# A change to a kernel

A Trainium2 kernel in raw Bass. Each change is traced through the code before it is run; then its result is given, and at the end why.

## The inputs

From the reference program:

~~~python
kernel_name = 'mk_hybrid_d1_jaxref_r4_aa5c6a'
~~~

The reference program's inputs, by name, type and shape:

~~~text
L0_attn_a_x: float32 [4, 1024, 256]
L0_attn_a_M_init: float32 [256, 256]
L0_attn_a_eta_w: float32 [256]
L0_attn_a_eta_b: float32 [1]
L0_attn_a_alpha_w: float32 [256]
L0_attn_a_alpha_b: float32 [1]
L0_attn_a_gate_w: float32 [256]
L0_attn_a_gate_b: float32 [1]
L0_attn_a_vg_w1: float32 [256, 256]
L0_attn_a_vg_w2: float32 [256, 256]
L0_attn_b_Wqkv: float32 [768, 256]
L0_attn_b_bqkv: float32 [768]
L0_attn_b_Wo: float32 [256, 256]
L0_attn_b_bo: float32 [256]
L0_ffn_gate_w: float32 [8, 256]
L0_ffn_w_gate: float32 [8, 256, 352]
L0_ffn_w_up: float32 [8, 256, 352]
L0_ffn_w_down: float32 [8, 352, 256]
L0_ffn_sw_gate: float32 [256, 352]
L0_ffn_sw_up: float32 [256, 352]
L0_ffn_sw_down: float32 [352, 256]
L0_ffn_shared_gate_w: float32 [1, 256]
~~~

## The kernel

This version passes the check below. Parts that the changes do not touch are left out, as marked.

~~~python
import concourse.bass as bass
from concourse import mybir
from contextlib import ExitStack
F32 = mybir.dt.float32
I32 = mybir.dt.int32
U32 = mybir.dt.uint32
BF16 = mybir.dt.bfloat16
ALU = mybir.AluOpType
ACT = mybir.ActivationFunctionType
AX = mybir.AxisListType
P = 128
B, S, D = 4, 1024, 256
# ... lines 13 to 15 left out
E, TOPK, I = 8, 2, 352
# ... lines 17 to 34 left out
def ffn_phase(nc, tag, X, stats, ident, ones, work, W, weights_loaded, xn_d, ys, store=None):
# ... lines 36 to 38 left out
    with ctx:
# ... lines 40 to 68 left out
        both = choices()
# ... lines 70 to 95 left out
        ps = [ctx.enter_context(nc.psum_tensor(f"{tag}_ps{i}", [P, 512], F32)) for i in range(8)]
# ... lines 97 to 136 left out
        def _(sp):
# ... lines 138 to 151 left out
            if store is not None:
                sp.wait_ge(store[1], 16 * NT // GS)
        @block.gpsimd
        def _(pool):
# ... lines 156 to 170 left out
            def fetch(j, u, free=None):
                if free is not None:
# ... lines 173 to 204 left out
            if store is not None:
# ... lines 206 to 210 left out
        def _(act):
# ... lines 212 to 215 left out
            with act.Fori(0, NT // 2) as tt:
                for u in range(2):
                    act.wait_ge(l_T, tt * 2 + (u + 1))
                    nc.scalar.copy(srcT[u][:, :, :].rearrange("p k t -> p (k t)"), ps[u][:, 0:D]).then_inc(l_srcT, 1)
# ... lines 220 to 222 left out
            def source_out(n, u):
                act.wait_ge(T_done, n + 1)
                nc.scalar.copy(srcT[u][:, :, :].rearrange("p k t -> p (k t)"), psT[:, 0:D]).then_inc(srcT_ready, 1)
# ... lines 226 to 228 left out
            def y_out(n, s, sent=None):
                act.wait_ge(d_done, n + 1)
                if sent is not None:
                    act.wait_ge(y_sent[(s - 2) % SRC], sent)
                nc.scalar.copy(yb[s % 2][:, :], psD[:, 0:D]).then_inc(y_ready, 1)
# ... lines 234 to 238 left out
            def step(n, n0, u, k, i=0):
# ... lines 240 to 242 left out
                before = n0 + u - 1
                if NA <= before and (k == "routed" or before < LAST):
                    j = before - NA
# ... lines 246 to 257 left out
        def _(dve):
# ... lines 259 to 345 left out
            def one_hots(i):
                c = slice(i * PIECE, (i + 1) * PIECE)
# ... lines 348 to 397 left out
            def combine(t, s, count):
# ... lines 399 to 408 left out
                if store is None:
                    for i in range(2):
                        nc.vector.bn_stats(stats[:, t + i, :], X[:, t + i, :])
            def step(n, n0, u, k, between=None):
# ... lines 413 to 418 left out
                if between is not None:
# ... lines 420 to 430 left out
            for n in range(NA):
                step(n, n, 0, "shared", finding.get(n, (lambda: one_hots(n - 4)) if 0 <= n - 4 < CH // PIECE else None))
# ... lines 433 to 445 left out
        def _(pe):
            def transpose_rows(bank, u):
                for k in range(KD):
                    last = nc.tensor.transpose(bank[:, k * P:(k + 1) * P], src[u][:, k * P:(k + 1) * P], ident[:, :])
# ... lines 450 to 491 left out
            def gate_up(n, u, e):
# ... lines 493 to 497 left out
                for half, (bank, done) in enumerate(((psG, g_done), (psU, u_done))):
                    for k in range(KD):
                        last = nc.tensor.matmul(bank[u][:, 0:I], srcT[u][:, k, :],
                                                W["gate_up"][:, k, e, half * I:(half + 1) * I],
# ... lines 502 to 510 left out
            def down(n, u, e, before):
                pe.wait_ge(hidT_ready, n + 1)
                if before == "shared":
                    pe.wait_ge(d_used, n)
                elif before == "routed":
                    pe.wait_ge(y_ready, n - NA)
                elif before == "late":
# ... lines 518 to 558 left out
HALVES = P // CHUNK
# ... lines 560 to 562 left out
def memory_phase(nc, tag, X, x_loaded, stats, ident, ones, work, m0T, w1T, w2T, weights_loaded, rates_w, rates_b, gate_w, gate_b, later_loads):
# ... lines 564 to 566 left out
    with ctx:
# ... lines 568 to 585 left out
        half = sb("half", [P, HALVES])
# ... lines 587 to 604 left out
        ps = [ctx.enter_context(nc.psum_tensor(f"{tag}_ps{i}", [P, 512], F32)) for i in range(8)]
        psO = [ps[0:2], ps[2:4]]; psU = ps[4:6]; psE = ps[6]; psF = ps[7]
# ... lines 607 to 626 left out
        def _(pool):
# ... lines 628 to 631 left out
            nc.gpsimd.memset(half[:, :], 0.0)
# ... lines 633 to 635 left out
            nc.gpsimd.memset(half[0:CHUNK, 0:1], 1.0 / CHUNK)
            nc.gpsimd.memset(half[CHUNK:P, 1:2], 1.0 / CHUNK)
# ... lines 638 to 652 left out
        def _(act):
            nc.scalar.preload_act_table(ACT.Sqrt)
            def scales(b):
                tiles = slice(b * TB, (b + 1) * TB)
# ... lines 657 to 660 left out
            def chunks_out(b, cc, u):
                act.wait_ge(T_done, cc * 2 + (b * TB + u + 1))
                for k in range(KD):
                    last = nc.scalar.copy(xT[:, k, bass.ds(cc * 4 + 2 * u, HALVES), b, 0:CHUNK],
# ... lines 665 to 690 left out
            def step(tq, v, first=False):
# ... lines 692 to 695 left out
                for o in range(KD):
                    act.wait_ge(o_done, t * KD + (o + 1))
                    nc.scalar.copy(y[q][:, o, :, c, :], psO[c][o][:, 0:B * XC].rearrange("p (b x) -> p b x", b=B)[:, :, 0:CHUNK]
# ... lines 699 to 703 left out
                nc.scalar.copy(Erow[0:ROWS, :], psE[0:ROWS, D:2 * D]).then_inc(Erow_ready, 1)
# ... lines 705 to 710 left out
        def _(dve):
# ... lines 712 to 714 left out
            def scales(b):
                tiles = slice(b * TB, (b + 1) * TB)
# ... lines 717 to 734 left out
                halves = half[:, None, :].to_broadcast([P, TB, HALVES])
# ... lines 736 to 816 left out
            def step(tq, v, no_result, first=False):
# ... lines 818 to 821 left out
                for o in range(KD):
                    out = psO[v % 2][o][:, 0:B * XC].rearrange("p (b c) -> p b c", b=B)
# ... lines 824 to 895 left out
        def _(pe):
# ... lines 897 to 941 left out
            def first_memory(t, v, o):
                for k in range(KD):
                    nc.tensor.matmul(psO[v % 2][o][:, 0:B * XC], m0T[:, k, o * P:(o + 1) * P],
# ... lines 945 to 953 left out
                                     start=(k == 0), stop=False, skip_group_check=True)
            def result_outputs(tq, v, i):
                q = 0 if v >= 2 else 1
                b = v % 2 * 2 + i
                pe.wait_ge(y_scaled, tq * 4 + (2 if v >= 2 else 0))
                for o in range(KD):
                    last = nc.tensor.matmul(psF[:, o * P:(o + 1) * P], y[q][:, o, b, :, :].rearrange("p c s -> p (c s)"),
                                            ident[:, :], start=False, stop=(o == KD - 1), skip_group_check=True)
                last.then_inc(f_done, 1)
            def step(tq, v, no_result, first=False, last_step=False):
                t = tq * 4 + v
                q, c = v // 2, v % 2
                if not first:
                    pe.wait_ge(Erow_ready, t)
                for o in range(KD):
                    nc.tensor.matmul(psO[v % 2][o][:, 0:B * XC], Erow[:, o * P:(o + 1) * P],
                                     G[:, t, :, :].rearrange("p b c -> p (b c)"), start=False, stop=True).then_inc(o_done, 1)
                if not last_step:
                    if not first:
                        pe.wait_ge(ye_ready, t)
                    first_memory(t + 1, v + 1, 0)
                pe.wait_ge(y_copied, t * KD + KD)
                if not first:
                    pe.wait_ge(n2_ready, t)
                for j in range(KD):
                    for o in range(KD):
                        last = nc.tensor.matmul(psU[j][:, 0:B * CHUNK], w1T[:, o, j * P:(j + 1) * P],
                                                y[q][:, o, :, c, :], start=(o == 0), stop=(o == KD - 1))
                    last.then_inc(u_done, 1)
                if not last_step:
                    first_memory(t + 1, v + 1, 1)
                if not no_result:
                    result_hidden(tq, v, 0)
                    result_outputs(tq, v, 0)
                pe.wait_ge(hs_ready, t * KD + KD)
                for o in range(KD):
                    for j in range(KD):
                        last = nc.tensor.matmul(psE[:, o * B:(o + 1) * B], w2s[:, j, o * P:(o + 1) * P], hs[:, j, :],
                                                start=(j == 0), stop=(j == KD - 1))
                last.then_inc(e_done, 1)
                if not no_result:
                    result_hidden(tq, v, 1)
                pe.wait_ge(ET_ready, t + 1)
                for o in range(KD):
                    last = nc.tensor.matmul(psE[0:ROWS, D + o * P:D + (o + 1) * P], ET[:, o, :, :].rearrange("p t b -> p (t b)"),
                                            ident[:, :], start=True, stop=True)
                last.then_inc(ER_done, 1)
                pe.wait_ge(prods_ready, t + 1)
                nc.tensor.matmul(psU[1][:, 256:256 + 2 * B], ones[:, :], prods[:, :, :].rearrange("p q b -> p (q b)"),
                                 start=True, stop=True).then_inc(pq_done, 1)
                if not no_result:
                    result_outputs(tq, v, 1)
            for o in range(KD):
                first_memory(0, 0, o)
            for v in range(4):
                step(0, v, v < 2, v == 0)
            with pe.Fori(1, NC // 4 - 1) as tq:
                for v in range(4):
                    step(tq, v, False)
            for v in range(4):
                step(NC // 4 - 1, v, False, False, v == 3)
            for v in range(2):
                for i in range(2):
                    result_hidden(NC // 4, v, i)
                    result_outputs(NC // 4, v, i)
HEADS, HD = 16, 16
GROUP = 4
NG = HEADS // GROUP
CT = 4
CW = CT * P
NCH = TOKENS // CW
QT = S // P
HALF = 512
Q_PARTS = [0, 0, 0, 1, 1, 2]
K_PARTS = [0, 1, 2, 0, 1, 0]
KROWS = len(Q_PARTS) * HD
MROWS = KROWS + 3
VC = HD + 1
UNITS = QT * GROUP
SLOTS = 2 * QT
# ... lines 1034 to 1039 stand in the diff
        self.ks = [sb(f"ks{g}", [MROWS, GROUP, S], BF16) for g in range(NG)]
        self.va = [sb(f"va{g}", [P, QT, GROUP * VC]) for g in range(NG)]
        self.mx = [sb(f"mx{v}", [P, UNITS]) for v in range(2)]
        self.mxr = sb("mxr", [P, QT * GROUP])
        self.zeros = sb("zeros", [P, QT * GROUP])
        self.mx3 = sb("mx3", [P, QT, GROUP, 3], BF16)
        self.mxT = [sb(f"mxT{v}", [GROUP * 3, S], BF16) for v in range(2)]
        self.loaded = [sem(f"loaded{g}") for g in range(NG)]
        self.v_loaded = [sem(f"v_loaded{g}") for g in range(NG)]
        self.unit_done = sem("unit_done")
        self.unit_used = sem("unit_used")
        self.mx_ready = sem("mx_ready")
        self.mxT_done = sem("mxT_done")
        self.mxT_ready = sem("mxT_ready")
        self.mx_rows = [sem(f"mx_rows{g}") for g in range(NG)]
        self.rows_ready = sem("rows_ready")
def following(b, g):
    return (b, g + 1) if g + 1 < NG else (b + 1, 0)
def before(b, g, n):
    return b * (NG * n) + g * n
def load_group(sp, a, b, g, qk_d, v_d):
    for dst, w, parts in ((a.qs, 0, Q_PARTS), (a.ks, 1, K_PARTS)):
        for i, part in enumerate(parts):
            sp.dma_start(dst[g][i * HD:(i + 1) * HD, :, :],
                         qk_d[w, part, b, g * GROUP * HD:(g + 1) * GROUP * HD, :]
                         .rearrange("(r d) t -> d r t", d=HD)).then_inc(a.loaded[g], 16)
    sp.dma_start(a.va[g][:, :, :], v_d[b, g, :, :, :]).then_inc(a.v_loaded[g], 16)
def by_columns(nc, out, stationary, moving):
    for j in range(0, P, 32):
        last = nc.tensor.matmul(out[j:j + 32, :], stationary[:, j:j + 32], moving, start=True, stop=True,
                                tile_position=(0, j), skip_group_check=True)
    return last
def maximum_products(nc, a, bank, g, v):
    q, r = divmod(v, GROUP)
    for h in range(2):
        product = by_columns(nc, bank[:, h, :], a.qs[g][0:KROWS, r, q * P:(q + 1) * P],
                             a.ks[g][0:KROWS, r, h * HALF:(h + 1) * HALF])
    return product
def maximum_reduction(nc, a, bank, g, v):
    return nc.vector.tensor_reduce(a.mx[g % 2][:, v:v + 1], bank[:, :, :].rearrange("p h k -> p (h k)"), AX.X, ALU.max)
def maximum_parts(nc, pool, a, g, found):
    pool.wait_ge(*found)
    mx = a.mx[g % 2]
    part = lambda i: a.mx3[:, :, :, i].rearrange("p q r -> p (q r)")
    nc.gpsimd.tensor_tensor(part(0), mx[:, :], a.zeros[:, :], ALU.add)
    pool.drain()
    nc.gpsimd.tensor_tensor(a.mxr[:, :], mx[:, :], part(0), ALU.subtract)
    pool.drain()
    nc.gpsimd.tensor_copy(part(1), a.mxr[:, :])
    pool.drain()
    nc.gpsimd.tensor_tensor(part(2), a.mxr[:, :], part(1), ALU.subtract).then_inc(a.mx_ready, 1)
def maxima_rows(nc, pe, a, bank, identb, b, g, v, bank_free):
    pe.wait_ge(a.mx_ready, before(b, g, 1) + 1)
    if bank_free is not None:
        pe.wait_ge(*bank_free)
    for q in range(QT // 2):
        last = nc.tensor.matmul(bank[0:GROUP * 3, q * P:(q + 1) * P],
                                a.mx3[:, v * (QT // 2) + q, :, :].rearrange("p r c -> p (r c)"),
                                identb[:, :], start=True, stop=True)
    last.then_inc(a.mxT_done, 1)
def maxima_out(nc, act, a, bank, b, g, v):
    act.wait_ge(a.mxT_done, before(b, g, 2) + (v + 1))
    nc.scalar.copy(a.mxT[g % 2][:, v * HALF:(v + 1) * HALF], bank[0:GROUP * 3, :]).then_inc(a.mxT_ready, 1)
def place_rows(sp, a, b, g):
    sp.wait_ge(a.mxT_ready, before(b, g, 2) + 2)
    for r in range(GROUP):
        sp.dma_start(a.qs[g][KROWS:MROWS, r, :], a.mxT[g % 2][r * 3:(r + 1) * 3, :]).then_inc(a.mx_rows[g], 16)
def attention_phase(nc, tag, X, stats, ident, identb, wqk, wv, bqk, bv, bo, weights_loaded, qk_d, v_d, O):
    ctx = ExitStack()
    sems = []
    ctx.callback(release, nc, sems)
    with ctx:
        sb = lambda n, s, d=F32: ctx.enter_context(nc.sbuf_tensor(f"{tag}_{n}", s, d))
        sem = lambda n: new_semaphore(nc, sems, f"{tag}_{n}")
        a = HandedOn(sb, sem)
        qkv_phase(nc, f"{tag}_qkv", X, stats, ident, identb, wqk, wv, bqk, bv, bo, weights_loaded, a, qk_d, v_d)
        scores_phase(nc, f"{tag}_scores", ident, identb, a, qk_d, v_d, O)
def qkv_phase(nc, tag, X, stats, ident, identb, wqk, wv, bqk, bv, bo, weights_loaded, a, qk_d, v_d):
    ctx = ExitStack()
    sems = []
    ctx.callback(release, nc, sems)
    with ctx:
# ... lines 1122 to 1129 left out
        vt = [[sb(f"vt{u}{j}", [P, HEADS, VC]) for j in range(CT)] for u in range(2)]
        ps = [ctx.enter_context(nc.psum_tensor(f"{tag}_ps{i}", [P, 512], F32)) for i in range(6)]
        psT, psQ, psV = ps[0:2], ps[2:4], ps[4:6]
        psS = ctx.enter_context(nc.psum_tensor(f"{tag}_psS", [P, 2, HALF], F32))
# ... lines 1134 to 1148 left out
        def _(sp):
            for c in range(NCH):
                u = c % 2
                b, half = divmod(c, NCH // B)
                for m in range(NM):
                    sp.wait_ge(lo_ready, c * NM + m + 1)
                    sp.dma_start(qk_d[m // KD, :, b, (m % KD) * P:(m % KD + 1) * P, half * CW:(half + 1) * CW]
                                 .rearrange("s p t -> p s t"), parts[u][m][:, :, :]).then_inc(parts_stored[u], 16)
                for j in range(CT):
                    sp.wait_ge(v_ready, c * CT + j + 1)
                    sp.dma_start(v_d[b, :, :, half * CT + j, :].rearrange("g p c -> p g c"),
                                 vt[u][j][:, :, :].rearrange("p (g h) c -> p g (h c)", g=NG)).then_inc(v_stored[u], 16)
# ... lines 1161 to 1166 left out
                if 1 <= c < 1 + NG:
# ... lines 1168 to 1172 left out
        def _(pool):
            nc.gpsimd.memset(a.zeros[:, :], 0.0).then_inc(a.rows_ready, 1)
            pool.wait_ge(a.rows_ready, 1)
            for g in range(NG):
# ... lines 1177 to 1190 left out
        def _(act):
# ... lines 1192 to 1194 left out
            def rows_out(c):
                act.wait_ge(T_done, c + 1)
                for k in range(KD):
                    last = nc.scalar.copy(xT[c % 2][:, k, :], psT[k][:, :])
# ... lines 1199 to 1203 left out
            def middle(c, m):
                act.wait_ge(rest_ready, c * NM + m + 1)
                nc.scalar.copy(parts[c % 2][m][:, 1, :], rest[m][:, :]).then_inc(mid_ready, 1)
# ... lines 1207 to 1222 left out
        def _(dve):
            nc.vector.memset(eps[:, :], EPS)
            for u in range(2):
                for j in range(CT):
                    nc.vector.memset(vt[u][j][:, :, HD:VC], 1.0)
# ... lines 1228 to 1273 left out
                last.then_inc(T_done, 1)
            def maxima(c, i):
                for g, v in early_maxima(c, i):
                    if v == 0:
                        pe.wait_ge(a.loaded[g], 16 * 2 * len(Q_PARTS))
                    if (g, v) != (0, 0):
                        pe.wait_ge(a.unit_used, g * UNITS + v)
                    maximum_products(nc, a, psS, g, v).then_inc(a.unit_done, 1)
            rows_in(0)
            pe.wait_ge(*weights_loaded)
            for c in range(NCH):
                u = c % 2
                pe.wait_ge(xT_ready, c + 1)
                for m in range(NM):
                    if c * NM + m >= 2:
                        pe.wait_ge(rest_ready, c * NM + m - 1)
                    for k in range(KD):
                        last = nc.tensor.matmul(psQ[m % 2][:, :], wqk[:, k, m * P:(m + 1) * P], xT[u][:, k, :],
                                                start=(k == 0), stop=(k == KD - 1))
                    last.then_inc(qk_done, 1)
                    maxima(c, m)
                if c == NCH - 1:
                    for v in range(2):
                        maxima_rows(nc, pe, a, psT[v], identb, 0, 0, v, None)
                if c + 1 < NCH:
                    rows_in(c + 1)
                for j in range(CT):
                    if c * CT + j >= 2:
                        pe.wait_ge(v_ready, c * CT + j - 1)
                    for k in range(KD):
                        last = nc.tensor.matmul(psV[j % 2][:, 0:D], xT[u][:, k, j * P:(j + 1) * P], wv[:, k, :],
                                                start=(k == 0), stop=(k == KD - 1))
                    last.then_inc(v_done, 1)
                    maxima(c, NM + j)
def taken_along(b, g, s):
    nb, ng = following(b, g)
    first = (s + LEAD) % SLOTS * SHARE
    if s >= SLOTS - LEAD:
        nb, ng = following(nb, ng)
    return nb, ng, range(first, first + SHARE) if in_range(nb, ng) else ()
def in_range(b, g):
    return not (isinstance(b, int) and b >= B)
MAX_T = (SLOTS - LEAD, SLOTS - LEAD + 1)
SUMS_T = (2, QT + 2)
def units_before(b, g, s):
    uses = lambda g, s: len(taken_along(b, g, s)[2]) + (s in SUMS_T)
    here = sum(uses(gg, x) for gg in range(g) for x in range(SLOTS)) + sum(uses(g, x) for x in range(s))
    return b * (NG * (UNITS + len(SUMS_T))) + here, here % 2
def exps_of(b, g):
    uses = []
    for s in range(SLOTS):
        uses += [(s, r) for r in range(GROUP)]
        if s in MAX_T and in_range(*following(b, g)):
            uses.append(MAX_T.index(s))
    return uses
def scores_phase(nc, tag, ident, identb, a, qk_d, v_d, O):
    ctx = ExitStack()
    sems = []
    ctx.callback(release, nc, sems)
    with ctx:
        sb = lambda n, s, d=F32: ctx.enter_context(nc.sbuf_tensor(f"{tag}_{n}", s, d))
        sem = lambda n: new_semaphore(nc, sems, f"{tag}_{n}")
        qs, ks, va, loaded, v_loaded = a.qs, a.ks, a.va, a.loaded, a.v_loaded
        mxT_ready, mx_rows = a.mxT_ready, a.mx_rows
        pt = [sb(f"pt{v}", [P, GROUP, HALF]) for v in range(2)]
        osb = [sb(f"osb{h}", [P, HALF]) for h in range(2)]
        rden = [sb(f"rden{h}", [P, QT // 2, GROUP]) for h in range(2)]
        psS = [ctx.enter_context(nc.psum_tensor(f"{tag}_psS{h}", [P, 2, HALF], F32)) for h in range(2)]
        psE = [ctx.enter_context(nc.psum_tensor(f"{tag}_psE{h}", [P, HALF], F32)) for h in range(E_BANKS)]
        psO = ctx.enter_context(nc.psum_tensor(f"{tag}_psO", [P, HALF], F32))
        psO_cleared = sem("psO_cleared")
        s_done = sem("s_done"); s_used = sem("s_used")
        e_done = sem("e_done"); p_ready = sem("p_ready"); pv_done = sem("pv_done")
        o_ready = sem("o_ready")
        EARLY = 4
        exps_before = lambda b, g, s, r: before(b, g, SLOTS * GROUP) + (s * GROUP + r)
        block = ctx.enter_context(nc.Block())
        @block.sync
        def _(sp):
            def group(b, g, last):
# ... lines 1354 to 1360 stand in the diff
                    group(b, g, False)
            for g in range(NG):
                group(B - 1, g, True)
        @block.gpsimd
        def _(pool):
            def parts(b, g):
                maximum_parts(nc, pool, a, following(b, g)[1], (s_used, units_before(b, g, SLOTS - LEAD)[0]))
            with pool.Fori(0, B - 1) as b:
                for g in range(NG):
                    parts(b, g)
            for g in range(NG - 1):
                parts(B - 1, g)
        @block.scalar
        def _(act):
            nc.scalar.preload_act_table(ACT.Exp)
            def exps(b, g, s, r, first=False):
# ... lines 1377 to 1398 stand in the diff
            slots(0, 0, range(EARLY), first=True)
            with act.Fori(0, B - 1) as b:
                for g in range(NG):
                    slots(b, g, range(EARLY, SLOTS))
                    slots(*following(b, g), range(EARLY))
            for g in range(NG):
# ... lines 1405 to 1411 stand in the diff
            def divide(b, g, h, use, bank):
                dve.wait_ge(s_done, use + 1)
                view = psS[bank][:, 0, :].rearrange("p (t r c) -> p t r c", r=GROUP, c=32)
                nc.vector.reciprocal(rden[h][:, :, :], view[:, :, :, HD])
                dve.drain()
                tiles = bass.ds(b * QT + h * (QT // 2), QT // 2)
                nc.vector.tensor_tensor(O[:, tiles, g * GROUP * HD:(g + 1) * GROUP * HD]
                                        .rearrange("p t (r c) -> p t r c", c=HD), view[:, :, :, 0:HD],
                                        rden[h][:, :, :, None].to_broadcast([P, QT // 2, GROUP, HD]),
                                        ALU.mult).then_inc(s_used, 1)
            def slots(b, g, which, first=False):
                for s in which:
                    use, bank = units_before(b, g, s)
                    nb, ng, which_max = taken_along(b, g, s)
                    for v in which_max:
                        dve.wait_ge(s_done, use + 1)
                        maximum_reduction(nc, a, psS[bank], ng, v).then_inc(s_used, 1)
                        use, bank = use + 1, 1 - bank
                    if s == SUMS_T[0] and not first:
                        divide(*(b, g - 1) if g else (b - 1, NG - 1), 1, use, bank)
                    elif s == SUMS_T[0]:
                        dve.wait_ge(s_done, use + 1)
                        dve.drain().then_inc(s_used, 1)
                    if s == SUMS_T[1]:
                        divide(b, g, 0, use, bank)
            slots(0, 0, range(EARLY), first=True)
            with dve.Fori(0, B - 1) as b:
                for g in range(NG):
                    slots(b, g, range(EARLY, SLOTS))
                    slots(*following(b, g), range(EARLY))
            for g in range(NG):
                slots(B - 1, g, range(EARLY, SLOTS))
                if g + 1 < NG:
                    slots(B - 1, g + 1, range(EARLY))
            use, bank = units_before(B - 1, NG - 1, SLOTS)
            divide(B - 1, NG - 1, 1, use, bank)
        @block.tensor
        def _(pe):
            def bank_of_exps(b, g, use, first=False):
                uses = exps_of(b, g)
                if use < E_BANKS:
                    if not first:
                        pe.wait_ge(p_ready, before(b, g, SLOTS * GROUP) + (use - E_BANKS + 1))
                elif isinstance(uses[use - E_BANKS], tuple):
                    pe.wait_ge(p_ready, exps_before(b, g, *uses[use - E_BANKS]) + 1)
                else:
                    pe.wait_ge(mxT_ready, before(*following(b, g), 2) + (uses[use - E_BANKS] + 1))
                return psE[use % E_BANKS]
            def scores(b, g, s, r, first=False):
                half, kt = divmod(s, QT)
# ... lines 1462 to 1477 stand in the diff
                if not (first and use < 2):
# ... lines 1479 to 1485 stand in the diff
                last.then_inc(s_done, 1)
            def slots(b, g, which, first=False, last=False):
                nb, ng = following(b, g)
                pb, pg = (b, g - 1) if g else (b - 1, NG - 1)
                for s in which:
                    use, bank = units_before(b, g, s)
                    mb, mg, units = taken_along(b, g, s)
                    if s == 0:
# ... lines 1494 to 1513 stand in the diff
                        pe.wait_ge(s_used, use - 1)
                        pe.drain().then_inc(s_done, 1)
                    if s == SUMS_T[1]:
                        sums_T(b, g, 0, use, bank)
                    if s in MAX_T and not last:
                        v = MAX_T.index(s)
                        maxima_rows(nc, pe, a, bank_of_exps(b, g, exps_of(b, g).index(v)), identb, nb, ng, v, None)
            pe.wait_ge(psO_cleared, 1)
            slots(0, 0, range(EARLY), first=True)
            with pe.Fori(0, B - 1) as b:
                for g in range(NG):
                    slots(b, g, range(EARLY, SLOTS))
                    slots(*following(b, g), range(EARLY))
            for g in range(NG):
# ... lines 1528 to 1534 stand in the diff
    ctx = ExitStack()
    sems = []
    ctx.callback(release, nc, sems)
    with ctx:
        sb = lambda n, s, d=F32: ctx.enter_context(nc.sbuf_tensor(f"{tag}_{n}", s, d))
        sem = lambda n: new_semaphore(nc, sems, f"{tag}_{n}")
        o = [sb(f"o{u}", [P, D]) for u in range(4)]
        oT = [sb(f"oT{u}", [P, KD, P]) for u in range(2)]
        psT = [ctx.enter_context(nc.psum_tensor(f"{tag}_psT{u}", [P, 512], F32)) for u in range(2)]
        psY = [ctx.enter_context(nc.psum_tensor(f"{tag}_psY{u}", [P, 512], F32)) for u in range(2)]
        o_copied = sem("o_copied"); T_done = sem("T_done"); oT_ready = sem("oT_ready"); y_done = sem("y_done"); y_used = sem("y_used")
        block = ctx.enter_context(nc.Block())
        @block.scalar
        def _(act):
            def rows_out(t, u):
                act.wait_ge(T_done, t + 1)
                nc.scalar.copy(oT[u % 2][:, :, :].rearrange("p k t -> p (k t)"), psT[u % 2][:, 0:D]).then_inc(oT_ready, 1)
            for u in range(4):
                nc.scalar.copy(o[u][:, :], O[:, u, :]).then_inc(o_copied, 1)
            with act.Fori(0, NT // 4 - 1) as tt:
                for u in range(4):
                    rows_out(tt * 4 + u, u)
                    nc.scalar.copy(o[u][:, :], O[:, tt * 4 + (u + 4), :]).then_inc(o_copied, 1)
            for u in range(4):
                rows_out(NT - 4 + u, u)
        @block.vector
        def _(dve):
            with dve.Fori(0, NT // 4) as tt:
                for u in range(4):
                    t = tt * 4 + u
                    dve.wait_ge(y_done, t + 1)
                    nc.vector.tensor_tensor(X[:, t, :], X[:, t, :], psY[u % 2][:, 0:D], ALU.add).then_inc(y_used, 1)
                    dve.wait_ge(y_used, t + 1)
                    nc.vector.bn_stats(stats[:, t, :], X[:, t, :])
        @block.tensor
        def _(pe):
            def transposes(t, u, first=False):
                pe.wait_ge(o_copied, t + 1)
                if not first:
                    pe.wait_ge(oT_ready, t - 1)
                for k in range(KD):
                    last = nc.tensor.transpose(psT[u % 2][:, k * P:(k + 1) * P], o[u][:, k * P:(k + 1) * P], ident[:, :])
                last.then_inc(T_done, 1)
            def product(t, u, first=False):
                pe.wait_ge(oT_ready, t + 1)
                if not first:
                    pe.wait_ge(y_used, t - 1)
                for k in range(KD):
                    last = nc.tensor.matmul(psY[u % 2][:, 0:D], oT[u % 2][:, k, :], wo[:, k, :],
                                            start=(k == 0), stop=(k == KD - 1))
                last.then_inc(y_done, 1)
            transposes(0, 0, True)
            pe.wait_ge(*weights_loaded)
            for t in range(3):
                transposes(t + 1, t + 1, t == 0)
                product(t, t, t < 2)
            with pe.Fori(0, NT // 4 - 1) as tt:
                for u in range(4):
                    t = tt * 4 + (3 + u)
                    transposes(t + 1, u)
                    product(t, (3 + u) % 4)
            product(NT - 1, 3)
def memory_moe_attention_moe_kernel(nc, x, m0T, w1T, w2T, rates_w, rates_b, gate_w, gate_b,
                                    gate_up, down_a, down_b, router, wqk, wv, wo, bqk, bv, bo, out):
    ctx = ExitStack()
    with ctx:
        def alloc(where, name, shape, dtype=F32):
            return where.enter_context(nc.sbuf_tensor(name, shape, dtype))
        X = alloc(ctx, "X", [P, NT, D])
        stats = alloc(ctx, "stats", [P, NT, 6])
        ident = alloc(ctx, "ident", [P, P]); identb = alloc(ctx, "identb", [P, P], BF16)
        ones = alloc(ctx, "ones", [P, P])
        work = alloc(ctx, "work", [P, NT, D])
        W = {"router": alloc(ctx, "W_router", [P, KD, E + 1])}
        Wqk = alloc(ctx, "Wqk", [P, KD, 2 * D]); Wv = alloc(ctx, "Wv", [P, KD, D])
        Bqk = alloc(ctx, "Bqk", [P, 2 * KD]); Bv = alloc(ctx, "Bv", [P, D]); Bo = alloc(ctx, "Bo", [P, D])
        xn_d = nc.dram_tensor("normalised_rows", [TOKENS, D], F32).ap()
        ys = nc.dram_tensor("expert_rows", [ROWS_ALL + SLOTS_ALL, D], F32).ap()
        qk_d = nc.dram_tensor("query_key_parts", [2, 3, B, D, S], BF16).ap()
        v_d = nc.dram_tensor("values", [B, NG, P, QT, GROUP * VC], F32).ap()
# ... lines 1615 to 1622 left out
        with first_half:
# ... lines 1624 to 1639 left out
            with nc.Block() as block:
                @block.sync
                def _(sp):
                    for q, loaded in enumerate(x_loaded):
                        tiles = slice(q * NT // len(x_loaded), (q + 1) * NT // len(x_loaded))
# ... lines 1645 to 1723 left out
~~~

## The check

Each version is built for the chip and then run in the instruction-level simulator with its race detector on. The run must end, and the outputs must be finite and agree with the reference within bounds. A version can fail by a data race, a semaphore race, a deadlock, NaN or inf, wrong values, a read of memory that it has not written, or a refusal by the build. The simulator fills memory that was never written with NaN and refuses most reads of bytes that still belong to an earlier tile.

## Change 1, to the kernel above

~~~diff
--- before.py
+++ after.py
@@ -1034,6 +1034,7 @@
 SHARE = UNITS // SLOTS
 LEAD = 4
 E_BANKS = 3
+PV_COLS = HALF // 2
 class HandedOn:
     def __init__(self, sb, sem):
         self.qs = [sb(f"qs{g}", [MROWS, GROUP, S], BF16) for g in range(NG)]
@@ -1354,7 +1355,7 @@
                 if not (last and g == NG - 1):
                     place_rows(sp, a, *following(b, g))
                 if not last:
-                    sp.wait_ge(pv_done, before(b, g, SLOTS) + SLOTS)
+                    sp.wait_ge(pv_done, before(b, g, 2 * SLOTS) + 2 * SLOTS)
                     load_group(sp, a, b + 1, g, qk_d, v_d)
             with sp.Fori(0, B - 1) as b:
                 for g in range(NG):
@@ -1377,22 +1378,22 @@
                 use = exps_of(b, g).index((s, r))
                 act.wait_ge(e_done, exps_before(b, g, s, r) + 1)
                 if not first:
-                    act.wait_ge(pv_done, before(b, g, SLOTS) + (s - 1))
+                    act.wait_ge(pv_done, before(b, g, 2 * SLOTS) + 2 * (s - 1))
                 nc.scalar.activation(pt[s % 2][:, r, :], psE[use % E_BANKS][:, :], ACT.Exp,
                                      scale=HD ** -0.5).then_inc(p_ready, 1)
-            def sums_out(b, g, h):
-                act.wait_ge(pv_done, before(b, g, SLOTS) + (h + 1) * QT)
-                nc.scalar.copy(osb[h][:, :], psO[:, :]).then_inc(o_ready, 1)
+            def sums_out(b, g, h, part):
+                act.wait_ge(pv_done, before(b, g, 2 * SLOTS) + (2 * ((h + 1) * QT - 1) + part + 1))
+                cols = slice(part * PV_COLS, (part + 1) * PV_COLS)
+                nc.scalar.copy(osb[h][:, cols], psO[:, cols]).then_inc(o_ready, 1)
             def slots(b, g, which, first=False, last=False):
                 for s in which:
-                    for r in (0, 1):
+                    for r in range(GROUP):
                         exps(b, g, s, r, first and s < 2)
-                    if s == 0 and not first:
-                        sums_out(*(b, g - 1) if g else (b - 1, NG - 1), 1)
-                    if s == QT:
-                        sums_out(b, g, 0)
-                    for r in (2, 3):
-                        exps(b, g, s, r, first and s < 2)
+                        part = {(0, 1): 0, (1, 0): 1}.get((s % QT, r))
+                        if part is not None and s >= QT:
+                            sums_out(b, g, 0, part)
+                        elif part is not None and not first:
+                            sums_out(*(b, g - 1) if g else (b - 1, NG - 1), 1, part)
                     if s in MAX_T and not last:
                         v = MAX_T.index(s)
                         maxima_out(nc, act, a, psE[exps_of(b, g).index(v) % E_BANKS], *following(b, g), v)
@@ -1405,7 +1406,8 @@
                 slots(B - 1, g, range(EARLY, SLOTS), last=g == NG - 1)
                 if g + 1 < NG:
                     slots(B - 1, g + 1, range(EARLY))
-            sums_out(B - 1, NG - 1, 1)
+            for part in range(2):
+                sums_out(B - 1, NG - 1, 1, part)
         @block.vector
         def _(dve):
             nc.vector.memset(psO[:, :], 0.0).then_inc(psO_cleared, 1)
@@ -1462,16 +1464,18 @@
                 bank = bank_of_exps(b, g, exps_of(b, g).index((s, r)), first)
                 by_columns(nc, bank[:, :], ks[g][0:MROWS, r, kt * P:(kt + 1) * P],
                            qs[g][0:MROWS, r, half * HALF:(half + 1) * HALF]).then_inc(e_done, 1)
-            def sums(b, g, s, first=False):
+            def sums(b, g, s, part, first=False):
                 half, kt = divmod(s, QT)
-                pe.wait_ge(p_ready, exps_before(b, g, s, GROUP))
-                if s == 0:
-                    pe.wait_ge(v_loaded[g], b * 16 + 16)
+                if part == 0:
+                    pe.wait_ge(p_ready, exps_before(b, g, s, GROUP))
+                    if s == 0:
+                        pe.wait_ge(v_loaded[g], b * 16 + 16)
                 if kt == 0 and not first:
-                    pe.wait_ge(o_ready, before(b, g, 2) + half)
+                    pe.wait_ge(o_ready, before(b, g, 4) + (2 * half + part - 1))
+                cols = slice(part * PV_COLS, (part + 1) * PV_COLS)
                 for r in range(GROUP):
-                    last = nc.tensor.matmul(psO[32 * r:32 * r + VC, :], va[g][:, kt, r * VC:(r + 1) * VC],
-                                            pt[s % 2][:, r, :], start=(kt == 0), stop=(kt == QT - 1),
+                    last = nc.tensor.matmul(psO[32 * r:32 * r + VC, cols], va[g][:, kt, r * VC:(r + 1) * VC],
+                                            pt[s % 2][:, r, cols], start=(kt == 0), stop=(kt == QT - 1),
                                             tile_position=(0, 32 * r), skip_group_check=True)
                 last.then_inc(pv_done, 1)
             def unit(b, g, s, ng, v, use, bank, first=False):
@@ -1479,7 +1483,7 @@
                     pe.wait_ge(s_used, use - 1)
                 maximum_products(nc, a, psS[bank], ng, v).then_inc(s_done, 1)
             def sums_T(b, g, h, use, bank):
-                pe.wait_ge(o_ready, before(b, g, 2) + (h + 1))
+                pe.wait_ge(o_ready, before(b, g, 4) + 2 * (h + 1))
                 pe.wait_ge(s_used, use - 1)
                 for q in range(QT // 2):
                     last = nc.tensor.transpose(psS[bank][:, 0, q * P:(q + 1) * P], osb[h][:, q * P:(q + 1) * P], ident[:, :])
@@ -1494,20 +1498,18 @@
                         pe.wait_ge(mx_rows[g], b * (16 * GROUP) + 16 * GROUP)
                     if s == SLOTS - LEAD and units:
                         pe.wait_ge(loaded[mg], mb * (16 * 12) + 16 * 12)
-                    for v in units[0:1]:
-                        unit(b, g, s, mg, v, use, bank, first)
-                        use, bank = use + 1, 1 - bank
-                    for r in (0, 1):
-                        scores(b, g, s, r, first and s == 0)
-                    for v in units[1:2]:
-                        unit(b, g, s, mg, v, use, bank, first)
-                        use, bank = use + 1, 1 - bank
-                    if s >= 1:
-                        sums(b, g, s - 1, first and s == 1)
-                    elif not first:
-                        sums(pb, pg, SLOTS - 1)
-                    for r in (2, 3):
-                        scores(b, g, s, r, first and s == 0)
+                    def earlier_sums(part):
+                        if s >= 1:
+                            sums(b, g, s - 1, part, first and s == 1)
+                        elif not first:
+                            sums(pb, pg, SLOTS - 1, part)
+                    for part in range(2):
+                        scores(b, g, s, 2 * part, first and s == 0)
+                        for v in units[part:part + 1]:
+                            unit(b, g, s, mg, v, use, bank, first)
+                            use, bank = use + 1, 1 - bank
+                        scores(b, g, s, 2 * part + 1, first and s == 0)
+                        earlier_sums(part)
                     if s == SUMS_T[0] and not first:
                         sums_T(pb, pg, 1, use, bank)
                     elif s == SUMS_T[0]:
@@ -1528,7 +1530,8 @@
                 slots(B - 1, g, range(EARLY, SLOTS), last=g == NG - 1)
                 if g + 1 < NG:
                     slots(B - 1, g + 1, range(EARLY))
-            sums(B - 1, NG - 1, SLOTS - 1)
+            for part in range(2):
+                sums(B - 1, NG - 1, SLOTS - 1, part)
             use, bank = units_before(B - 1, NG - 1, SLOTS)
             sums_T(B - 1, NG - 1, 1, use, bank)
 def out_projection_phase(nc, tag, X, stats, ident, wo, weights_loaded, O):
~~~

### Trace

1. Hunks in order.
 - `PV_COLS = HALF // 2` = 256.
 - `sp`: the `pv_done` wait becomes `2 * SLOTS` per group.
 - `exps`: the `pv_done` wait becomes `2 * (s - 1)`. `sums_out` takes `part` and copies 256 columns of `psO` to `osb[h]`.
 - ACT `slots`: copies after exps (0,1) and (1,0) modulo QT. The tail loops over both parts.
 - PE `sums`: split by `part`, column slice of `psO` and `pt`, new `o_ready` count.
 - `sums_T`: `o_ready` counted by 4 per group.
 - PE `slots`: the order becomes scores, unit, scores, sums part, twice. The tail does two parts.

2. Constants: QT = 8, SLOTS = 16, GROUP = 4, UNITS = 32, SHARE = 2, MAX_T = (12, 13), SUMS_T = (2, 10). PSUM here is `psS` 2 x 2 banks, `psE` 3, `psO` 1, so 8 in all, unchanged. `psO` is [128, 512] fp32, exactly one 2 KiB bank, and both column halves lie in it.

3. Are the `pv_done` counts right? Each `sums(b, g, s, part)` increments once, so there are 32 per group. `pt[s % 2]` was last read by slot s-2, whose second part brings the count to 2(s-1) within the group. For s = 2 that is 2; for s = 15 it is 28; for s = 0 of group 1 it is 32 - 2 = 30, which is slot 14 of group 0. The `sp` wait for 32 covers every read of `va[g]`. The counts hold.

4. `sums_out` for h = 0, part 0 waits 2*7+0+1 = 15, which is `sums(7, 0)`. Part 1 waits 16. For h = 1 the values are 31 and 32. Each names the last matmul group on those columns.

5. Does `o_ready` guard the same columns? There are four increments per group, all by ACT in order. At s = 8, part 0 waits 4G + 1 and part 1 waits 4G + 2. At s = 0 of group G, part 0 waits 4G - 1 (previous h = 1, part 0) and part 1 waits 4G. For identical bytes, reads precede overwrites. `sums_T` waits 4G + 2 or 4G + 4, both parts of its `osb[h]`.

6. Can it deadlock around slot 8? PE slot 8 is scores(8,0), unit, scores(8,1), sums(7,0), scores(8,2), unit, scores(8,3), sums(7,1). ACT is exps(8,0), exps(8,1), copy part 0 (needs 15), exps(8,2), exps(8,3), exps(9,0), copy part 1 (needs 16).
 - scores(8,2) is use 34 and waits for the exp of use 31, (7,3). scores(8,3) is use 35 and waits for use 32, (8,0). Neither needs the copy.
 - In slot 9, scores(9,0) waits for exp (8,1), scores(9,1) for (8,2), and sums(8,0) for (8,3) and `o_ready` 1. sums(8,1) follows scores(9,3), which needs exp (9,0), and waits `o_ready` 2; the copy sits directly after exp (9,0).
 No cycle appears. At the tail, PE issues both sums parts and ACT copies at 31 and 32, then `sums_T` waits 4. That ends.

7. Units: `units[part:part + 1]` gives v0 then v1 with `use` and `bank` advancing as before. DVE consumes the same sequence. `earlier_sums` is called within its own trip, so its captured names are current.

8. What keeps ACT's copy of part 0 off the bank while PE works on part 1? ACT may start `nc.scalar.copy(osb[h][:, cols], psO[:, cols])` once `pv_done` is 15. After raising 15, PE goes on to sums(7,1), which writes `psO[..., 256:512]`. Its waits are: `if part == 0` excludes the `p_ready` wait, and `if kt == 0` excludes `o_ready`, since kt = 7. From step 6, scores(8,2) and (8,3) need exps that precede the copy in ACT's queue. The unit waits on `s_used`, incremented by DVE, which in slot 8 only reduces `psS` and needs nothing from this copy. So no edge runs from the copy's completion to sums(7,1), and none the other way, because the copy needs only 15.

9. Different columns do not help: the Trainium skill's PSUM page says a TensorE write and a ScalarE read of one bank and 32-partition quadrant at the same time collide even at disjoint columns, and that guarding must be per bank and quadrant. The copy spans all 128 partitions; the matmuls write each quadrant from 32*r. The old code waited for all sums of the half, and the next write waited on `o_ready`, so bank use alternated.

10. The mirror case: sums(8,0) waits only `o_ready` 1 and writes columns 0:256, while copy part 1 (ready at `pv_done` 16, after exp (9,0)) reads columns 256:512. This is unordered again. Both repeat at every half.

11. Do the start flags survive the split? At kt = 0, sums(8,0) with `start=True` writes columns 0:256 and sets their bits. Then sums(8,1) with `start=True` writes 256:512. The same page states that a first matmul clears the written-bits of the whole 2 KiB bank for the quadrants it touches. So columns 0:256 have clear bits when sums(9,0) arrives with `start=False`, and it overwrites instead of adding. The kt = 0 contribution to queries 0:256 is lost, from numerator and denominator alike.

12. Does it begin in the first half? sums(0,0), sums(0,1), then sums(1,0): the same order, with the loss in `psO[:, 0:256]` at once. `skip_group_check=True` keeps a group check from being relied on here. The values stay finite: key tiles 1 to 7 still give a positive denominator, so attention is softmax over 896 of 1024 keys for half of the queries. That is finite and clearly wrong. Columns 256:512 come out right, because nothing starts after sums(8,1) until the next half.

13. Weighing. Two independent faults stand, so a pass is very unlikely. The lost kt = 0 products are certain on every schedule, but show only when outputs are compared at the end. The unordered sharing of `psO`'s bank is present on every schedule as missing order, and a detector that treats a bank as the unit should report it during the run, first around slot 8 of group 0, between `sums(7, 1)` and the part 0 copy. If it looks at bytes alone, wrong values would remain. The forecast is the bank race, with wrong values as the alternative.

Verdict before the run: it fails with a data race (chance of passing: 3 in 100).

### Result

The version failed with a data race.

~~~text
PsumBankConflict: PSUM bank conflict (core 0): Activation READ(att_scores_psO) and the earlier PE WRITE(att_scores_psO) both use PSUM bank 7, partitions 0-31, and nothing orders them: the earlier instruction is PE instruction #2877 and engine Activation is only synchronized with PE instructions through #2860.
Prior Instruction I-11316 :  PE Matmult out=[dt.float32@att_scores_psO_set+256:[[512, 17], [1, 256]]] in=[dt.float32@att_scores_pt1_set+256:[[2048, 128], [1, 256]], dt.float32@att_va0_set+476:[[544, 128], [1, 17]]] start_tensor_calc=False stop_tensor_calc=True tile_size=(128, 32) tile_position=(0, 0) 
Current Instruction I-7836 : ACT TensorCopy wait:S[att_scores_pv_done]>=R[Activation_tmp_7833] out=[dt.float32@att_scores_osb0_set:[[512, 128], [1, 256]]] in=[dt.float32@att_scores_psO_set:[[512, 128], [1, 256]]]  update:S[att_scores_o_ready]++1
~~~

## Trying a fix

Steps 8 and 9 found this: Activation's copy of `psO` columns 0:256 is synchronized only through PE #2860, while #2877 writes columns 256:512 of bank 7, as `sums(7, 1)` does. Step 10's mirror wait and step 11's `start` share the slip: one bank, treated as two.

~~~diff
--- before.py
+++ after.py
@@ -1383,5 +1383,5 @@
                                      scale=HD ** -0.5).then_inc(p_ready, 1)
             def sums_out(b, g, h, part):
-                act.wait_ge(pv_done, before(b, g, 2 * SLOTS) + (2 * ((h + 1) * QT - 1) + part + 1))
+                act.wait_ge(pv_done, before(b, g, 2 * SLOTS) + 2 * (h + 1) * QT)
                 cols = slice(part * PV_COLS, (part + 1) * PV_COLS)
                 nc.scalar.copy(osb[h][:, cols], psO[:, cols]).then_inc(o_ready, 1)
@@ -1472,9 +1472,9 @@
                         pe.wait_ge(v_loaded[g], b * 16 + 16)
                 if kt == 0 and not first:
-                    pe.wait_ge(o_ready, before(b, g, 4) + (2 * half + part - 1))
+                    pe.wait_ge(o_ready, before(b, g, 4) + 2 * half)
                 cols = slice(part * PV_COLS, (part + 1) * PV_COLS)
                 for r in range(GROUP):
                     last = nc.tensor.matmul(psO[32 * r:32 * r + VC, cols], va[g][:, kt, r * VC:(r + 1) * VC],
-                                            pt[s % 2][:, r, cols], start=(kt == 0), stop=(kt == QT - 1),
+                                            pt[s % 2][:, r, cols], start=(kt == 0 and part == 0), stop=(kt == QT - 1),
                                             tile_position=(0, 32 * r), skip_group_check=True)
                 last.then_inc(pv_done, 1)
~~~

Both copies now wait for 16 or 32 `pv_done` counts, and the next half waits for both copies. Part 0 clears the bank's bits, so part 1 overwrites without `start`. The new risk is a deadlock: `sums(7, 1)` needs exp (8,0), ahead of the first copy, and `sums(8, 0)` follows scores(9,0), whose exp precedes the second copy. No cycle appears. A checker that dislikes the unstarted part 1 remains a small risk. Chance of passing: 91 in 100.

The patched version passed the check.

The pass bears out the bank order as the cure on the simulated schedule; the patched version was not run on a chip. It gives up the overlap of either column copy with a `sums` part, and keeps the split and both copies. Part 1's `o_ready` wait is now redundant. A wait in `sums(7, 1)` for the part 0 copy could have ordered that pair instead. No run tested the `start` hunk alone.

## Why change 1 failed

The rule is the one on the Trainium skill's PSUM page: a TensorE write and a ScalarE read need order per bank and quadrant. Before the change, one copy waited for the whole half and the next half waited for that copy. A chip run is at risk too (not run): the page measured this pairing as a collision error with mostly wrong data for the reader. Nothing in the failing version prevents the overlap.

The trace in hindsight. Step 8 decided it, naming the pair that the message prints, and step 9 supplied the rule that disjoint columns do not help. The recount agrees on the `pv_done` targets 15, 16, 31 and 32, on the `o_ready` waits 4G + 1, 4G + 2, 4G - 1 and 4G, and on uses 34 and 35 waiting for 31 and 32.

Step 10's last sentence goes one half too far for the mirror case: after the last half no `sums` follows, so only the first pair occurs there. The result settles step 13's doubt: the message names bank 7, partitions 0-31, for disjoint columns, so the checker goes by bank and partitions and not by bytes. Step 10's mirror race and step 11's lost kt = 0 products were not run to a report. The patched version has neither: the next half waits for both copies, and `start=(kt == 0 and part == 0)` clears the bits once per half.

To carry over. When accumulation into one PSUM bank is split by columns, check that every copy out is ordered, before or after, against every TensorE write to that bank and quadrant, whichever columns each touches. Check also that no matmul with `start=True` falls in that bank and quadrant while another group there still has products to add.
